# A change to a kernel

A Trainium2 kernel in raw Bass. Each change is traced through the code before it is run; then its result is given, and at the end why.

## The inputs

From the reference program:

~~~python
kernel_name = 'mk_cond_seq_d4_seqx_r8_38a781'
~~~

The reference program's inputs, by name, type and shape:

~~~text
x: float32 [32, 128, 144]
cond_1152: float32 [32, 144]
L0_cond_w_adaln: float32 [144, 864]
L0_cond_b_adaln: float32 [864]
L0_cond_w_qkv: float32 [144, 432]
L0_cond_b_qkv: float32 [432]
L0_cond_w_proj: float32 [144, 144]
L0_cond_b_proj: float32 [144]
L0_cond_w_gate: float32 [144, 4]
L0_cond_w1: float32 [4, 144, 576]
L0_cond_b1: float32 [4, 576]
L0_cond_w2: float32 [4, 576, 144]
L0_cond_b2: float32 [4, 144]
L1_cond_W_qkv: float32 [144, 432]
L1_cond_b_qkv: float32 [432]
L1_cond_W_proj: float32 [144, 144]
L1_cond_b_proj: float32 [144]
L1_cond_W_fc1: float32 [144, 576]
L1_cond_b_fc1: float32 [576]
L1_cond_W_fc2: float32 [576, 144]
L1_cond_b_fc2: float32 [144]
L1_cond_W_ada: float32 [144, 864]
L1_cond_b_ada: float32 [864]
L2_cond_g1: float32 [1]
L2_cond_g2: float32 [1]
L2_cond_qkv_w: float32 [432, 144]
L2_cond_qkv_b: float32 [432]
L2_cond_qg: float32 [1]
L2_cond_kg: float32 [1]
L2_cond_proj_w: float32 [144, 144]
L2_cond_proj_b: float32 [144]
L2_cond_fc1_w: float32 [576, 144]
L2_cond_fc1_b: float32 [576]
L2_cond_fc2_w: float32 [144, 576]
L2_cond_fc2_b: float32 [144]
L2_cond_ada_w: float32 [864, 144]
L2_cond_ada_b: float32 [864]
L3_cond_qkv_w: float32 [144, 432]
L3_cond_qkv_b: float32 [432]
L3_cond_proj_w: float32 [144, 144]
L3_cond_proj_b: float32 [144]
L3_cond_fc1_w: float32 [144, 576]
L3_cond_fc1_b: float32 [576]
L3_cond_fc2_w: float32 [576, 144]
L3_cond_fc2_b: float32 [144]
L3_cond_ada_w: float32 [144, 864]
L3_cond_ada_b: float32 [864]
~~~

## The kernel

This version passes the check below. Parts that the changes do not touch are left out, as marked.

~~~python
import math
from contextlib import ExitStack
import concourse.bass as bass
from concourse import mybir
F32 = mybir.dt.float32
F32R = mybir.dt.float32r
BF16 = mybir.dt.bfloat16
I32 = mybir.dt.int32
ALU = mybir.AluOpType
ACT = mybir.ActivationFunctionType
AX = mybir.AxisListType
B, T, C = 32, 128, 144
H, D = 16, 9
HID = 576
E = 4
L = 4
G = 4
NG = B // G
TG = G * T
CM = 128
CR_CH = C - CM
REM = 4 * CR_CH + 2
# ... lines 23 to 27 left out
TOK_V = [96, 48]
TOK_KS = KS + TB
MASK = -1e30
KT = HID // 128 + 1
TAIL = HID - 128 * (KT - 1)
VS = D + 1
VW = H * VS + 32
CR = 64
# ... lines 36 to 41 left out
def build(nc, io):
    ctx = ExitStack()
    with ctx:
        def sb(name, shape, dt=F32):
            return ctx.enter_context(nc.sbuf_tensor(name, shape, dt))
        def sem(name):
            return ctx.enter_context(nc.semaphore(name))
        X = sb("X", [T, B, C])
# ... lines 50 to 52 left out
        identb = sb("identb", [128, 128], BF16)
# ... lines 54 to 59 left out
        wqkv = sb("wqkv", [CM, L, 3 * C])
# ... lines 61 to 64 left out
        rqkv = sb("rqkv", [REM, L, 3 * C], F32R)
# ... lines 66 to 71 left out
        gbuf = sb("gbuf", [T, 2, G, C])
# ... lines 73 to 77 left out
        hT = sb("hT", [CM, 2, TG])
        hmod = sb("hmod", [REM - 2, TG])
        hhi = sb("hhi", [REM - 2, TG], F32R)
        hr = sb("hr", [REM, 2, TG], F32R)
# ... lines 82 to 84 left out
        negm = sb("negm", [T, 2, H], BF16)
        mT = sb("mT", [H, 2, T], BF16)
        prob = sb("prob", [T, 4, 512])
        V = sb("V", [T, 2, G, VW])
        OT = sb("OT", [128, 2, 512])
        rec = sb("rec", [T, 2, H])
        On = sb("On", [T, G, C])
        Onr = sb("Onr", [T, G, 4, CR_CH])
        OnT = sb("OnT", [CM, TG])
        ohi = sb("ohi", [REM - 2, TG], F32R)
        onr = sb("onr", [REM, TG], F32R)
        gx = sb("gx", [T, 2, 2, C])
# ... lines 97 to 105 left out
        ss = sb("ss", [T, G, 2 * H])
# ... lines 107 to 110 left out
        sq = hid_f[:, G * 2 * C:(G + 2) * 2 * C].rearrange("t (b n) -> t b n", b=2)
# ... lines 112 to 121 left out
        bank = [ctx.enter_context(nc.psum_tensor(f"bank{i}", [128, 512], F32)) for i in range(8)]
# ... lines 123 to 131 left out
        q_w, q_r = sem("q_w"), sem("q_r")
        q_vw, q_vr, q_mask = sem("q_vw"), sem("q_vr"), sem("q_mask")
        q_m = [sem("q_m0"), sem("q_m1")]
        q_g = [sem("q_g0"), sem("q_g1")]
        s_ada, s_ht, s_hr, s_qk, s_qt = sem("s_ada"), sem("s_ht"), sem("s_hr"), sem("s_qk"), sem("s_qt")
        s_v, s_sm, s_mt, s_st, s_pv = sem("s_v"), sem("s_sm"), sem("s_mt"), sem("s_st"), sem("s_pv")
        s_ot, s_otok, s_ont, s_onr, s_pj = sem("s_ot"), sem("s_otok"), sem("s_ont"), sem("s_onr"), sem("s_pj")
        s_fc1, s_y, s_lg, s_vt = sem("s_fc1"), sem("s_y"), sem("s_lg"), sem("s_vt")
        a_si, a_gt, a_ht, a_p1, a_qt = sem("a_si"), sem("a_gt"), sem("a_ht"), sem("a_p1"), sem("a_qt")
# ... lines 141 to 151 stand in the diff
        block = ctx.enter_context(nc.Block())
        chunks = [("qkv", l) for l in range(1)] + [("proj", 0), ("gate", 0)] + [("fc1", L - 1 + e) for e in range(E)]
# ... lines 154 to 157 left out
        SPLIT = {"qkv": rqkv, "proj": rproj, "fc1": rfc1}
        def qk_tiles(l):
            return TOK_ROWS if l == 3 else QK_ROWS
        def written(l, n):
            return 144 * (n + 1) if l < 3 else 144 * 24 + 192 * (n + 1 - 24)
        def read(l, n):
            return 192 * (n + 1) if l < 3 else 192 * 24 + 288 * (n + 1 - 24)
# ... lines 165 to 353 left out
        def _(pe):
# ... lines 355 to 357 left out
            def layer_mods(l):
# ... lines 359 to 371 left out
                for k, col in enumerate((2 * C, 5 * C)):
                    pe.matmul(bank[o + 2][0:B, C * k:C * k + C], si[:], ada[:, l, col:col + C], start=True, stop=False)
                    mm = pe.matmul(bank[o + 2][0:B, C * k:C * k + C], sir[:], adar[:, l, col:col + C],
                                   start=False, stop=True)
                mm.then_inc(s_ada, 1)
            def t_main(n1, p, o):
                pe.wait_ge(d_xn, CR + 4 * (n1 + 1))
                for b in range(G):
                    mm = pe.transpose(bank[o][:, T * b:T * b + T], xn[:, p, b, 0:CM], ident[:])
                mm.then_inc(s_ht, 1)
            def t_rem(n1, p, o):
                pe.wait_ge(d_xr, CR + n1 + 1)
                pe.sem_inc(alone, 1)
                for b in range(G):
# ... lines 386 to 409 stand in the diff
                    pe.matmul(out, rqkv[:, l, cols], hr[:, p, :], start=False, stop=True).then_inc(s_qk, 1)
            def values_t(p):
                for m, rows in enumerate(TOK_V):
                    cols = slice(2 * C + TOK_V[0] * m, 2 * C + TOK_V[0] * m + rows)
                    out = bank[3 + m][0:rows, :]
                    pe.matmul(out, wqkv[:, 3, cols], hT[:, p, :], start=True, stop=False)
                    pe.matmul(out, rqkv[:, 3, cols], hr[:, p, :], start=False, stop=True).then_inc(s_vt, 1)
            def values(l, p, q):
                if l == 3:
                    for i in range(H // 2):
                        mm = pe.transpose(bank[3 + q][:, G * D * i:G * D * i + G * D],
                                          vT[:, H // 2 * q + i:H * T:H], ident[0:G * D, 0:G * D])
                    mm.then_inc(s_v, 1)
                    return
                for b in (2 * q, 2 * q + 1):
                    out = bank[3 + q][:, C * (b % 2):C * (b % 2) + C]
                    pe.matmul(out, hT[:, p, T * b:T * b + T], wqkv[:, l, 2 * C:3 * C], start=True, stop=False)
                    mm = pe.matmul(out, hr[:, p, T * b:T * b + T], rqkv[:, l, 2 * C:3 * C], start=False, stop=True)
                mm.then_inc(s_v, 1)
            def operand(l, side, p, b, h, with_max):
# ... lines 430 to 433 left out
                return qk[64 * s:64 * s + TOK_KS + with_max, p, side].rearrange("r h t -> r (h t)")[:, at + h:at + H * T:H]
            def scores_for_max(l, u, b, p, c):
                pe.wait_ge(d_sm, CR + 4 * u + c - 1)
                for i in range(4):
                    h = 4 * c + i
                    mm = pe.matmul(bank[3 + c % 2][:, T * i:T * i + T], operand(l, 0, p, b, h, 0),
                                   operand(l, 1, p, b, h, 0), start=True, stop=True)
                mm.then_inc(s_sm, 1)
# ... lines 442 to 448 stand in the diff
                    mm = pe.matmul(bank[c % 2][:, T * i:T * i + T], operand(l, 1, p, b, h, 1),
                                   operand(l, 0, p, b, h, 1), start=True, stop=True)
# ... lines 451 to 482 stand in the diff
                    for b in (2 * q, 2 * q + 1):
                        out = bank[5 + 2 * q][:, C * (b % 2):C * (b % 2) + C]
                        pe.matmul(out, OnT[:, T * b:T * b + T], wproj[:, l, :], start=True, stop=False)
                        mm = pe.matmul(out, onr[:, T * b:T * b + T], rproj[:, l, :], start=False, stop=True)
                    mm.then_inc(s_pj, 1)
            def attention(l):
                n0, m0 = 8 * l, 16 * l
                if l == 0:
# ... lines 491 to 495 left out
                    pe.wait_ge(d_set, CR + 2)
                else:
                    pe.wait_ge(a_gelu, CR + fc1_base[l])
                    pe.wait_ge(d_gate, CR + 2 * m0)
                for g in range(2):
                    if g == 1:
                        pe.wait_ge(d_r1, CR + 3 * n0 + 3)
                        if l == 2:
# ... lines 504 to 510 stand in the diff
                    elif g == 0:
                        if l == 2:
                            pe.wait_ge(a_qt, CR + 4)
                        values(l, 0, 0)
                        values(l, 0, 1)
                if l == 3:
                    pe.wait_ge(a_vt, CR + 4)
                    pe.wait_ge(q_vr, 16)
# ... lines 519 to 522 left out
                pe.wait_ge(d_hm, CR + 4 * (m0 + 2))
                if l == 2:
                    pe.wait_ge(a_qt, CR + 8)
                pe.wait_ge(q_r, read(l, n0))
                for j in range(3):
                    for c in range(4):
                        scores_for_max(l, 4 * n0 + j, j, 0, c)
                    if j < 2 and l < 3:
# ... lines 531 to 552 stand in the diff
                                pe.wait_ge(q_m[j % 2], 16 * (2 * n + j // 2 + 1))
                            if j == 0 and c < 2 and nxt:
                                pe.wait_ge(d_r1, CR + 3 * (n + 1) + c + 1)
                            else:
                                pe.wait_ge(a_exp, CR + K - 1)
                            scores(l, K, j, p, c)
                            if j > 0 or c >= 2:
                                kk = 4 * j + c - 2
                                weigh(K - 2, 4 * n + kk // 4, kk // 4, p, kk % 4)
# ... lines 562 to 596 stand in the diff
                    step(2 * i, 0, True, True)
                    step(2 * i + 1, 1, True, True)
                step(6, 0, False, True)
                step(7, 1, False, False)
            def mlp(l):
                m0 = 16 * l + 8
# ... lines 603 to 609 left out
                def first(e, f0):
                    for m in range(KT):
                        rows = min(128, HID - 128 * m)
                        cols = slice(128 * m, 128 * m + rows)
# ... lines 614 to 622 left out
                def second(e, f0, y0, n1):
                    k = fc1_slot(l, e)
                    for q in range(2):
# ... lines 626 to 629 left out
                        for b in (2 * q, 2 * q + 1):
                            out = bank[5 + q][:, C * (b % 2):C * (b % 2) + C]
                            for t in range(KT):
# ... lines 633 to 635 left out
                                mm = pe.matmul(out, hid[0:rows, t, T * b:T * b + T], wfc2[0:rows, k, t, :],
                                               start=(t == 0), stop=(t == KT - 1))
                        mm.then_inc(s_y, 1)
                def gate_logits(p):
                    for b in range(G):
                        out = bank[7][:, E * b:E * b + E]
                        pe.matmul(out, hT[:, p, T * b:T * b + T], wgate[:], start=True, stop=False)
                        mm = pe.matmul(out, hr[0:REM - 2, p, T * b:T * b + T], rgate[:], start=False, stop=True)
# ... lines 644 to 667 left out
            pe.wait_ge(a_si, CR + 2)
            for l in range(L):
                layer_mods(l)
            for l in range(L):
                attention(l)
# ... lines 673 to 679 stand in the diff
                for b in range(G):
                    at = bass.ds(G * g + b, 1)
# ... lines 682 to 689 stand in the diff
                    act.activation(parts[0:rows, m, 0, :], bank[m][0:rows, :], ACT.Copy).then_inc(a_p1, 1)
            def values_t_out(n, q_reuse):
                for m, rows in enumerate(TOK_V):
                    act.wait_ge(s_vt, CR + 2 * (n - 24) + m + 1)
                    if m == 0 and q_reuse:
                        act.wait_ge(q_vw, 32 * (n - 24))
                    act.activation(vt[0:rows, m, :], bank[3 + m][0:rows, :], ACT.Copy).then_inc(a_vt, 1)
            def head_squares(n):
                for b, o in enumerate((0, 1, 3, 4)):
                    r = 4 * (n - 16) + b
                    act.wait_ge(s_qt, CR + r + 1)
                    act.wait_ge(d_ss, CR + r - 1)
                    act.activation(sq[:, b % 2, :], bank[o][:, 0:2 * C], ACT.Square).then_inc(a_sq, 1)
                    act.activation(qs[:, b, :], bank[o][:, 0:2 * C], ACT.Copy).then_inc(a_qt, 1)
            def values_out(l, n, p, q):
                act.wait_ge(s_v, CR + 2 * n + q + 1)
                if l == 3:
                    out = V[:, p, :, VS * H // 2 * q:VS * H // 2 * (q + 1)].rearrange("t b (h e) -> t b h e", e=VS)
                    act.activation(out[:, :, :, 0:D], bank[3 + q][:, 0:2 * C].rearrange("t (h b d) -> t b h d", b=G, d=D),
                                   ACT.Copy).then_inc(a_v, 1)
                    return
                out = V[:, p, 2 * q:2 * q + 2, 0:H * VS].rearrange("t b (h e) -> t b h e", e=VS)[:, :, :, 0:D]
                act.activation(out, bank[3 + q][:, 0:2 * C].rearrange("t (b h d) -> t b h d", b=2, h=H), ACT.Copy) \
                    .then_inc(a_v, 1)
            def attention(l):
                n0, m0 = 8 * l, 16 * l
# ... lines 716 to 721 stand in the diff
                    if l == 3:
                        values_t_out(n0 + g, g > 0)
# ... lines 724 to 733 stand in the diff
                        nb = 4 * n + j
                        for c in range(4):
                            K = 4 * nb + c
                            act.wait_ge(s_st, CR + K + 1)
# ... lines 738 to 759 stand in the diff
                step(6, 0, False, True)
                step(7, 1, False, False)
            def mlp(l):
# ... lines 763 to 768 stand in the diff
                    for e in range(E if l == 0 else 1):
                        f0 = fc1_base[l] + FC1_OF[l] * g + KT * e
                        y0 = y_base[l] + Y_OF[l] * g + 2 * e
                        for m in range(KT):
                            rows = min(128, HID - 128 * m)
# ... lines 774 to 776 left out
                            act.activation(hid[0:rows, m, :], bank[2 + m % 3][0:rows, :], func) \
# ... lines 778 to 783 stand in the diff
                step(6, 0, True)
                step(7, 1, False)
            act.wait_ge(q_c, 16 * 9)
            act.activation(si[:], si[:], ACT.Silu).then_inc(a_si, 1)
            act.activation(sir[0:CR_CH], sir[0:CR_CH], ACT.Silu).then_inc(a_si, 1)
            for l in range(L):
                act.wait_ge(s_ada, CR + l + 1)
                act.activation(gsb[:, l, :], bank[3 * (l % 2) + 2][0:B, 0:2 * C], ACT.Tanh if l == 2 else ACT.Copy) \
                    .then_inc(a_gt, 1)
            act.wait_ge(d_mod, CR + L)
            act.wait_ge(q_gs, 16 * L)
            for l in range(L):
                attention(l)
# ... lines 797 to 805 stand in the diff
                n = WIDTH[what]
                rows = REM - 2 if what == "gate" else REM
                dve.wait_ge(q_st[i % NST], sum((16 if chunks[x][0] == "gate" else 32) for x in range(i % NST, i + 1, NST)))
                st = stage[0:rows, i % NST, 0:n]
                out = rgate[:] if what == "gate" else SPLIT[what][:, k, :]
                dve.wait_ge(d_ws, CR + i)
                dve.tensor_copy(wtmp[0:rows, 0:n], st).then_inc(d_wa, 1)
                dve.wait_ge(d_wa, CR + i + 1)
# ... lines 814 to 827 left out
            def normalise(l, g, p, n1):
                dve.wait_ge(g_rs, CR + n1 + 1)
                dve.wait_ge(s_hr, CR + n1 - 1)
                for b in range(G):
                    x = X[:, bass.ds(G * g + b, 1), :].rearrange("t b c -> t (b c)")
                    if l == 2:
                        dve.tensor_scalar(xn[:, p, b, :], x, rstd[:, p, b:b + 1], None, ALU.mult) \
                            .then_inc(d_xn, 1)
                    else:
                        dve.tensor_scalar(xn[:, p, b, :], x, mv[:, p, b, 0:1], rstd[:, p, b:b + 1],
                                          ALU.subtract, ALU.mult).then_inc(d_xn, 1)
                dve.wait_ge(d_xn, CR + 4 * (n1 + 1))
                dve.tensor_copy(xr[:, p], xn[:, p, :, CM:C].unsqueeze(2).to_broadcast([T, G, 4, CR_CH])) \
                    .then_inc(d_xr, 1)
            def mod_rem(l, which, g, p, n1, o):
                dve.wait_ge(s_hr, CR + n1 + 1)
                dve.wait_ge(d_hr, CR + n1)
                for b in range(G):
                    at = bass.ds(G * g + b, 1)
# ... lines 847 to 860 stand in the diff
                    dve.tensor_tensor(res[r, m % 2, :], bank[m][r, :], parts[r, m, 0, :], ALU.subtract) \
# ... lines 862 to 873 stand in the diff
                    cnt[0] += 1
                    ins.then_inc(d_nw, 1)
                    dve.wait_ge(d_nw, CR + k0 + cnt[0])
                dve.wait_ge(d_ss, CR + 4 * (r + 1))
                s, y, t = (a[:].rearrange("t b h -> t (b h)") for a in (ss, rs, rt))
# ... lines 879 to 894 left out
            def head_max(l, u, up, c):
                dve.wait_ge(s_sm, CR + 4 * u + c + 1)
                if l < 3:
                    dve.wait_ge(s_mt, CR + u - 1)
                elif c == 0:
                    dve.wait_ge(q_m[up], head_max.count)
                dve.tensor_reduce(negm[:, up, 4 * c:4 * c + 4], bank[3 + c % 2][:].rearrange("q (h k) -> q h k", k=T),
                                  AX.X, ALU.max, negate=True).then_inc(d_sm, 1)
            def max_out(u, up):
# ... lines 904 to 910 stand in the diff
                    dve.wait_ge(s_otok, CR + nb + 1)
                    o = bank[7][:].rearrange("q (h e) -> q h e", e=32)
                    if b == 0:
                        dve.wait_ge(s_onr, CR + normed.n)
                    dve.reciprocal(rec[:, b % 2, :], o[:, :, D]).then_inc(d_rec, 1)
                    dve.wait_ge(d_rec, CR + nb + 1)
# ... lines 917 to 936 stand in the diff
                    dve.wait_ge(q_x1, 16)
                for j in range(3):
                    for c in range(4):
                        head_max.count = 16 * (2 * n0 + j // 2)
                        head_max(l, 4 * n0 + j, j % 2, c)
                    if j < 2 and l < 3:
                        max_out.count = 16 * (2 * n0 + j // 2)
                        max_out(4 * n0 + j, j % 2)
# ... lines 945 to 982 stand in the diff
                    step(2 * i + 1, 1, True, True)
# ... lines 984 to 1016 left out
            def mlp(l):
                m0 = 16 * l + 8
                def gated(src, q, n1, p):
                    dve.wait_ge(g_x, CR + 2 * n1 + q - 1)
                    dve.tensor_tensor(gx[:, q, :, :], src, gbuf[:, p, 2 * q:2 * q + 2, :], ALU.mult) \
                        .then_inc(d_gate, 1)
                def step(g, p, nxt, gates):
                    n1 = m0 + g
                    if nxt:
                        stats(l, 1, g + 1, 1 - p, n1 + 1)
                        normalise(l, g + 1, 1 - p, n1 + 1)
                    if l == 0:
# ... lines 1029 to 1034 stand in the diff
                        for e in range(E):
                            for q in range(2):
                                dve.wait_ge(s_y, CR + y0 + 2 * e + q + 1)
                                if e:
                                    dve.wait_ge(d_y, CR + y0 + 2 * e + q - 1)
# ... lines 1040 to 1052 left out
                    else:
                        dve.wait_ge(q_g[p], gates)
                        for q in range(2):
                            dve.wait_ge(s_y, CR + y0 + q + 1)
                            gated(bank[5 + q][:, 0:2 * C].rearrange("t (b c) -> t b c", b=2), q, n1, p)
# ... lines 1058 to 1063 stand in the diff
                step(6, 0, True, 16 * (8 * l + 8))
                step(7, 1, False, 16 * (8 * l + 8))
            def replicate(l):
                dve.wait_ge(q_ada[l], 48)
                dve.wait_ge(s_ada, CR + l - 1)
                for a, src in ((0, ada[:, l, :]), (1, adar[:, l, :])):
                    rows = src.shape[0]
# ... lines 1071 to 1114 left out
        def _(pool):
# ... lines 1116 to 1139 left out
            def part3(l, n):
                for m, rows in enumerate(qk_tiles(l)):
                    r = slice(0, rows)
                    pool.wait_ge(d_p2, CR + 3 * n + m + 1)
                    pool.tensor_tensor(parts[r, m, 2, :], res[r, m % 2, :], parts[r, m, 1, :], ALU.subtract) \
                        .then_inc(g_p3, 1)
            def add_to_x(g, n1):
                for q in range(2):
                    pool.wait_ge(d_gate, CR + 2 * n1 + q + 1)
                    x = X[:, bass.ds(G * g + 2 * q, 2), :]
                    pool.tensor_tensor(x, x, gx[:, q, :, :], ALU.add).then_inc(g_x, 1)
            def attention(l):
                n0, m0 = 8 * l, 16 * l
# ... lines 1153 to 1160 stand in the diff
                    part3(l, n0 + g)
                with pool.Fori(0, 3) as i:
# ... lines 1163 to 1166 left out
            def mlp(l):
                m0 = 16 * l + 8
# ... lines 1169 to 1254 left out
~~~

## The check

Each version is built for the chip and then run in the instruction-level simulator with its race detector on. The run must end, and the outputs must be finite and agree with the reference within bounds. A version can fail by a data race, a semaphore race, a deadlock, NaN or inf, wrong values, a read of memory that it has not written, or a refusal by the build. The simulator fills memory that was never written with NaN and refuses most reads of bytes that still belong to an earlier tile.

## Change 1, to the kernel above

~~~diff
--- before.py
+++ after.py
@@ -141,11 +141,11 @@
         a_sq, a_exp, a_v, a_ot, a_ont = sem("a_sq"), sem("a_exp"), sem("a_v"), sem("a_ot"), sem("a_ont")
         a_gelu, a_vt = sem("a_gelu"), sem("a_vt")
         d_set, d_wa, d_ws, d_mod, d_stat = sem("d_set"), sem("d_wa"), sem("d_ws"), sem("d_mod"), sem("d_stat")
-        d_mv, d_xn, d_hm, d_ha, d_hr = sem("d_mv"), sem("d_xn"), sem("d_hm"), sem("d_ha"), sem("d_hr")
+        d_mv, d_xn, d_hm, a_ha, d_hr = sem("d_mv"), sem("d_xn"), sem("d_hm"), sem("a_ha"), sem("d_hr")
         d_r1, d_p2, d_sm, d_mt, d_rec = sem("d_r1"), sem("d_p2"), sem("d_sm"), sem("d_mt"), sem("d_rec")
-        d_on, d_oa, d_onr, d_gate, d_ss = sem("d_on"), sem("d_oa"), sem("d_onr"), sem("d_gate"), sem("d_ss")
+        d_on, a_oa, d_onr, d_gate, d_ss = sem("d_on"), sem("a_oa"), sem("d_onr"), sem("d_gate"), sem("d_ss")
         d_nw, d_qn, d_top, d_cw, d_y = sem("d_nw"), sem("d_qn"), sem("d_top"), sem("d_cw"), sem("d_y")
-        d_rep, d_xr, d_ox = sem("d_rep"), sem("d_xr"), sem("d_ox")
+        d_rep, d_xr, a_ox = sem("d_rep"), sem("d_xr"), sem("a_ox")
         g_zero, g_set, g_ra, g_rb, g_rc = sem("g_zero"), sem("g_set"), sem("g_ra"), sem("g_rb"), sem("g_rc")
         g_rd, g_rs, g_p3, g_x, g_ew = sem("g_rd"), sem("g_rs"), sem("g_p3"), sem("g_x"), sem("g_ew")
         alone = sem("alone")
@@ -386,24 +386,28 @@
                     mm = pe.transpose(bank[o][0:REM - 2, T * b:T * b + T],
                                       xr[:, p, b].rearrange("t r c -> t (r c)"), ident[:])
                 mm.then_inc(s_hr, 1)
-            def q_and_k(l, n, n1, p):
+            def q_and_k_by_token(l, n, n1, p):
                 pe.wait_ge(a_ht, CR + 4 * (n1 + 1))
                 pe.wait_ge(d_hr, CR + n1 + 1)
+                for b, o in enumerate((0, 1, 3, 4)):
+                    pe.matmul(bank[o][:, 0:2 * C], hT[:, p, T * b:T * b + T], wqkv[:, l, 0:2 * C],
+                              start=True, stop=False)
+                    pe.matmul(bank[o][:, 0:2 * C], hr[:, p, T * b:T * b + T], rqkv[:, l, 0:2 * C],
+                              start=False, stop=True).then_inc(s_qt, 1)
+            def q_and_k(l, n, n1, p, tiles):
                 if l == 2:
-                    for b, o in enumerate((0, 1, 3, 4)):
-                        pe.matmul(bank[o][:, 0:2 * C], hT[:, p, T * b:T * b + T], wqkv[:, l, 0:2 * C],
-                                  start=True, stop=False)
-                        pe.matmul(bank[o][:, 0:2 * C], hr[:, p, T * b:T * b + T], rqkv[:, l, 0:2 * C],
-                                  start=False, stop=True).then_inc(s_qt, 1)
                     pe.wait_ge(a_qt, CR + 4 * (n - 16 + 1))
                     pe.wait_ge(d_qn, CR + 8 * (n - 16 + 1))
-                    for m in range(3):
+                    for m in tiles:
                         for b in range(G):
                             mm = pe.transpose(bank[m][0:QK_ROWS[m], T * b:T * b + T],
                                               qs[:, b, 108 * m:108 * m + QK_ROWS[m]], ident[:])
                         mm.then_inc(s_qk, 1)
                     return
-                for m, rows in enumerate(qk_tiles(l)):
+                pe.wait_ge(a_ht, CR + 4 * (n1 + 1))
+                pe.wait_ge(d_hr, CR + n1 + 1)
+                for m in tiles:
+                    rows = qk_tiles(l)[m]
                     cols = slice(qk_tiles(l)[0] * m, qk_tiles(l)[0] * m + rows)
                     out = bank[m][0:rows, :]
                     pe.matmul(out, wqkv[:, l, cols], hT[:, p, :], start=True, stop=False)
@@ -442,7 +446,7 @@
             def turn_max(u, up):
                 pe.wait_ge(d_sm, CR + 4 * (u + 1))
                 pe.wait_ge(d_mt, CR + u)
-                pe.transpose(bank[5][:].bitcast(BF16)[0:H, 0:T], negm[:, up, :], identb[:]).then_inc(s_mt, 1)
+                pe.transpose(bank[7][:].bitcast(BF16)[0:H, 0:T], negm[:, up, :], identb[:]).then_inc(s_mt, 1)
             def scores(l, K, b, p, c):
                 for i in range(4):
                     h = 4 * c + i
@@ -451,32 +455,36 @@
                 mm.then_inc(s_st, 1)
             def weigh(K, nb, b, p, c):
                 pe.wait_ge(a_exp, CR + K + 1)
+                if c % 2 == 0:
+                    pe.wait_ge(a_ot, CR + 2 * nb - 1 + c // 2)
+                if c == 2 and b == 0:
+                    pe.wait_ge(d_gate, CR + weigh.gates)
                 if c == 0:
-                    pe.wait_ge(a_ot, CR + nb)
                     if b == 0:
                         pe.wait_ge(d_onr, CR + weigh.n)
                 for i in range(4):
                     h = 4 * c + i
-                    mm = pe.matmul(bank[6][32 * i:32 * i + 32, T * c:T * c + T], V[:, p, b, VS * h:VS * h + 32],
+                    mm = pe.matmul(bank[6 - c // 2][32 * i:32 * i + 32, T * (c % 2):T * (c % 2) + T], V[:, p, b, VS * h:VS * h + 32],
                                    prob[:, c, T * i:T * i + T], start=True, stop=True)
                 mm.then_inc(s_pv, 1)
             def to_tokens(nb, par):
-                pe.wait_ge(a_ot, CR + nb + 1)
+                pe.wait_ge(a_ot, CR + 2 * (nb + 1))
                 pe.wait_ge(d_on, CR + nb)
                 for c in range(4):
                     mm = pe.transpose(bank[7][:, T * c:T * c + T], OT[:, par, T * c:T * c + T], ident[:])
                 mm.then_inc(s_otok, 1)
-            def project(l, n, n1):
+            def turn_back(n):
                 pe.wait_ge(d_on, CR + 4 * (n + 1))
                 for b in range(G):
                     mm = pe.transpose(bank[7][:, T * b:T * b + T], On[:, b, 0:CM], ident[:])
                 mm.then_inc(s_ont, 1)
-                pe.wait_ge(d_ox, CR + n + 1)
+                pe.wait_ge(a_ox, CR + n + 1)
                 pe.sem_inc(alone, 1)
                 for b in range(G):
                     mm = pe.transpose(bank[6][0:REM - 2, T * b:T * b + T],
                                       Onr[:, b].rearrange("t r c -> t (r c)"), ident[:])
                 mm.then_inc(s_onr, 1)
+            def project(l, n):
                 pe.wait_ge(a_ont, CR + n + 1)
                 pe.wait_ge(d_onr, CR + n + 1)
                 for q in range(2):
@@ -504,7 +512,9 @@
                             pe.wait_ge(a_v, CR + 2 * (n0 + 1))
                     t_main(m0 + g, g, 2)
                     t_rem(m0 + g, g, 5)
-                    q_and_k(l, n0 + g, m0 + g, g)
+                    if l == 2:
+                        q_and_k_by_token(l, n0 + g, m0 + g, g)
+                    q_and_k(l, n0 + g, m0 + g, g, range(3))
                     if l == 3:
                         pe.wait_ge(a_vt, CR + 2 * g)
                         values_t(g)
@@ -531,22 +541,9 @@
                         turn_max(4 * n0 + j, j)
                 def step(g, p, f1, nxt):
                     n, n1 = n0 + g, m0 + g
-                    weigh.n = n
+                    weigh.n, weigh.gates = n, 2 * n1
                     for j in range(G):
                         nb = 4 * n + j
-                        if j == 0:
-                            pe.wait_ge(d_gate, CR + 2 * n1)
-                        if l < 3 and (j < 2 or nxt):
-                            turn_max(nb + 2, j % 2)
-                        if j == 1 and nxt:
-                            pe.wait_ge(q_r, read(l, n + 1))
-                        if j == 2 and f1:
-                            pe.wait_ge(d_r1, CR + 3 * (n + 2))
-                            t_main(n1 + 2, p, 2)
-                        if j == 3 and f1:
-                            if l < 3:
-                                pe.wait_ge(d_mt, CR + nb + 3)
-                            t_rem(n1 + 2, p, 5)
                         for c in range(4):
                             K = 4 * nb + c
                             if c == 0:
@@ -562,35 +559,58 @@
                             if j == 0:
                                 scores_for_max(l, nb + 3, 3, p, c)
                             elif nxt:
+                                if j == 1 and c == 0:
+                                    pe.wait_ge(q_r, read(l, n + 1))
                                 scores_for_max(l, nb + 3, j - 1, 1 - p, c)
+                            if c == 2 and l < 3 and (j < 2 or nxt):
+                                if j == 0:
+                                    pe.wait_ge(d_gate, CR + 2 * n1)
+                                elif j > 1:
+                                    pe.wait_ge(d_on, CR + nb - 1)
+                                turn_max(nb + 2, j % 2)
+                            if j == 1 and c == 1 and f1:
+                                pe.wait_ge(d_r1, CR + 3 * (n + 2))
+                                t_rem(n1 + 2, p, 2)
+                            if j == 2 and c == 2 and f1:
+                                pe.wait_ge(d_hm, CR + 4 * (n1 + 3))
+                                t_main(n1 + 2, p, 2)
                             if c == 3 and j > 0:
+                                if l < 3 and (j < 2 or nxt):
+                                    pe.wait_ge(d_mt, CR + nb + 3)
+                                elif l == 3 and j == 1:
+                                    pe.wait_ge(d_gate, CR + 2 * n1)
                                 to_tokens(nb - 1, (j - 1) % 2)
                     for c in (2, 3):
                         weigh(16 * n + 12 + c, 4 * n + 3, 3, p, c)
-                    if f1:
-                        pe.wait_ge(a_exp, CR + 16 * (n + 1))
-                        if l == 2:
-                            pe.wait_ge(d_sm, CR + 4 * (4 * n + 7))
-                        q_and_k(l, n + 2, n1 + 2, p)
                     if nxt:
                         pe.wait_ge(d_sm, CR + 4 * (4 * n + 7))
-                        if l == 3:
-                            if f1:
-                                values_t(p)
-                                pe.wait_ge(a_vt, CR + 2 * (n - 24 + 3))
-                                pe.sem_inc(alone, 1)
-                            pe.wait_ge(q_vr, 16 * (n - 24 + 2))
+                        if l == 2 and f1:
+                            pe.wait_ge(a_exp, CR + 16 * (n + 1))
+                            q_and_k_by_token(l, n + 2, n1 + 2, p)
+                            pe.wait_ge(a_qt, CR + 4 * (n - 16 + 3))
+                        if l < 3:
+                            values(l, 1 - p, 0)
+                            values(l, 1 - p, 1)
+                        elif f1:
+                            values_t(p)
+                    to_tokens(4 * n + 3, 1)
+                    if f1 and l != 2:
+                        pe.wait_ge(a_exp, CR + 16 * (n + 1))
+                        q_and_k(l, n + 2, n1 + 2, p, range(2))
+                    if nxt and l == 3:
+                        if f1:
+                            pe.wait_ge(a_vt, CR + 2 * (n - 24 + 3))
                             pe.sem_inc(alone, 1)
-                        if l == 2 and f1:
-                            pe.wait_ge(a_qt, CR + 4 * (n - 16 + 3))
+                        pe.wait_ge(q_vr, 16 * (n - 24 + 2))
+                        pe.sem_inc(alone, 1)
                         values(l, 1 - p, 0)
                         values(l, 1 - p, 1)
-                    to_tokens(4 * n + 3, 1)
-                    if f1:
-                        pe.wait_ge(d_hm, CR + 4 * (n1 + 3))
-                    if l < 3:
-                        pe.wait_ge(d_mt, CR + (4 * n + (6 if nxt else 4)))
-                    project(l, n, n1)
+                    turn_back(n)
+                    if f1 and l != 2:
+                        q_and_k(l, n + 2, n1 + 2, p, range(2, 3))
+                    project(l, n)
+                    if f1 and l == 2:
+                        q_and_k(l, n + 2, n1 + 2, p, range(3))
                     if nxt:
                         pe.wait_ge(a_v, CR + 2 * (n + 2))
                 with pe.Fori(0, 3) as i:
@@ -673,7 +693,8 @@
                 mlp(l)
         @block.scalar
         def _(act):
-            for x in (a_si, a_gt, a_ht, a_p1, a_qt, a_sq, a_exp, a_v, a_ot, a_ont, a_gelu, a_vt):
+            for x in (a_si, a_gt, a_ht, a_p1, a_qt, a_sq, a_exp, a_v, a_ot, a_ont, a_gelu, a_vt, a_ha, a_oa,
+                      a_ox):
                 act.sem_inc(x, CR)
             def mod_main(l, which, g, p, n1, o):
                 act.wait_ge(s_ht, CR + n1 + 1)
@@ -682,8 +703,13 @@
                     act.activation(hT[:, p, T * b:T * b + T], bank[o][:, T * b:T * b + T], ACT.Identity,
                                    scale=modm[:, l, 2 * which + 1, at], bias=modm[:, l, 2 * which, at]) \
                         .then_inc(a_ht, 1)
-            def part1(l, n, q_reuse):
-                for m, rows in enumerate(qk_tiles(l)):
+            def round_rem(n1):
+                act.wait_ge(d_hm, CR + 4 * (n1 + 1))
+                act.wait_ge(d_hr, CR + n1)
+                act.activation(hhi[:], hmod[:], ACT.Copy).then_inc(a_ha, 1)
+            def part1(l, n, q_reuse, tiles=range(3)):
+                for m in tiles:
+                    rows = qk_tiles(l)[m]
                     act.wait_ge(s_qk, CR + 3 * n + m + 1)
                     if m == 0 and q_reuse:
                         act.wait_ge(q_w, written(l, n - 1))
@@ -716,6 +742,7 @@
                 scale = 3.0 if l == 2 else float(D) ** -0.5
                 for g in range(2):
                     mod_main(l, 0, g, g, m0 + g, 2)
+                    round_rem(m0 + g)
                     if l == 2:
                         head_squares(n0 + g)
                     part1(l, n0 + g, n0 + g > 0)
@@ -724,10 +751,11 @@
                     if g == (l == 3):
                         values_out(l, n0, 0, 0)
                         values_out(l, n0, 0, 1)
-                def out_of_bank6(nb, par):
-                    act.wait_ge(s_pv, CR + 4 * (nb + 1))
+                def weighed_out(nb, par, half):
+                    act.wait_ge(s_pv, CR + 4 * nb + 2 * half + 2)
                     act.wait_ge(s_otok, CR + nb - 1)
-                    act.activation(OT[:, par, :], bank[6][:], ACT.Copy).then_inc(a_ot, 1)
+                    cols = slice(2 * T * half, 2 * T * half + 2 * T)
+                    act.activation(OT[:, par, cols], bank[6 - half][:, 0:2 * T], ACT.Copy).then_inc(a_ot, 1)
                 def step(g, p, f1, nxt):
                     n, n1 = n0 + g, m0 + g
                     for j in range(G):
@@ -738,22 +766,36 @@
                             act.wait_ge(s_pv, CR + K - 3)
                             act.activation(prob[:, c, :], bank[c % 2][:], ACT.Exp, scale=scale) \
                                 .then_inc(a_exp, 1)
+                            if j > 0 and c % 2 == 0:
+                                weighed_out(nb - 1, (j - 1) % 2, c // 2)
                             if j == 2 and c == 3 and f1:
                                 mod_main(l, 0, g + 2, p, n1 + 2, 2)
-                            if j > 0 and c == 2:
-                                out_of_bank6(nb - 1, (j - 1) % 2)
-                    out_of_bank6(4 * n + 3, 1)
-                    if f1:
-                        if l == 2:
-                            head_squares(n + 2)
-                        part1(l, n + 2, True)
-                        if l == 3:
-                            values_t_out(n + 2, True)
-                    if nxt:
+                            if j == 1 and c == 3 and f1:
+                                round_rem(n1 + 2)
+                    weighed_out(4 * n + 3, 1, 0)
+                    weighed_out(4 * n + 3, 1, 1)
+                    if f1 and l == 2:
+                        head_squares(n + 2)
+                    if nxt and l < 3:
+                        values_out(l, n + 1, 1 - p, 0)
+                        values_out(l, n + 1, 1 - p, 1)
+                    if f1 and l == 3:
+                        values_t_out(n + 2, True)
+                    act.wait_ge(d_on, CR + 4 * (n + 1))
+                    act.activation(Onr[:], On[:, :, CM:C].unsqueeze(2).to_broadcast([T, G, 4, CR_CH]), ACT.Copy) \
+                        .then_inc(a_ox, 1)
+                    if f1 and l != 2:
+                        part1(l, n + 2, True, range(2))
+                    if nxt and l == 3:
                         values_out(l, n + 1, 1 - p, 0)
                         values_out(l, n + 1, 1 - p, 1)
                     act.wait_ge(s_ont, CR + n + 1)
                     act.activation(OnT[:], bank[7][:], ACT.Copy).then_inc(a_ont, 1)
+                    act.wait_ge(s_onr, CR + n + 1)
+                    act.wait_ge(d_onr, CR + n)
+                    act.activation(ohi[:], bank[6][0:REM - 2, :], ACT.Copy).then_inc(a_oa, 1)
+                    if f1:
+                        part1(l, n + 2, True, range(3) if l == 2 else range(2, 3))
                 with act.Fori(0, 3) as i:
                     step(2 * i, 0, True, True)
                     step(2 * i + 1, 1, True, True)
@@ -763,6 +805,7 @@
                 m0 = 16 * l + 8
                 func = ACT.Gelu if l == 3 else ACT.Gelu_apprx_tanh
                 mod_main(l, 1, 0, 0, m0, 0)
+                round_rem(m0)
                 if l == 0:
                     act.wait_ge(d_ws, CR + len(chunks) + 1)
                 def step(g, p, nxt):
@@ -778,6 +821,7 @@
                                 .then_inc(a_gelu, 1)
                         if e == 0 and nxt:
                             mod_main(l, 1, g + 1, 1 - p, m0 + g + 1, 0)
+                            round_rem(m0 + g + 1)
                 with act.Fori(0, 3) as i:
                     step(2 * i, 0, True)
                     step(2 * i + 1, 1, True)
@@ -797,9 +841,8 @@
                 mlp(l)
         @block.vector
         def _(dve):
-            for x in (d_set, d_wa, d_ws, d_mod, d_stat, d_mv, d_xn, d_hm, d_ha, d_hr, d_r1, d_p2, d_sm, d_mt,
-                      d_rec, d_on, d_oa, d_onr, d_gate, d_ss, d_nw, d_qn, d_top, d_cw, d_y, d_rep, d_xr,
-                      d_ox):
+            for x in (d_set, d_wa, d_ws, d_mod, d_stat, d_mv, d_xn, d_hm, d_hr, d_r1, d_p2, d_sm, d_mt, d_rec,
+                      d_on, d_onr, d_gate, d_ss, d_nw, d_qn, d_top, d_cw, d_y, d_rep, d_xr):
                 dve.sem_inc(x, CR)
             def split_chunk(i):
                 what, k = chunks[i]
@@ -847,14 +890,13 @@
                     dve.tensor_scalar(hmod[:, T * b:T * b + T], bank[o][0:REM - 2, T * b:T * b + T],
                                       modr[:, l, 2 * which + 1, at], modr[:, l, 2 * which, at], ALU.mult, ALU.add) \
                         .then_inc(d_hm, 1)
-                dve.wait_ge(d_hm, CR + 4 * (n1 + 1))
-                dve.tensor_copy(hhi[:], hmod[:]).then_inc(d_ha, 1)
-                dve.wait_ge(d_ha, CR + n1 + 1)
+            def split_rem(p, n1):
+                dve.wait_ge(a_ha, CR + n1 + 1)
                 dve.scalar_tensor_tensor(hr[0:REM - 2, p, :], hhi[:].bitcast(F32), masks[0:REM - 2, 0:1], hmod[:],
                                          ALU.mult, ALU.add).then_inc(d_hr, 1)
-            def parts23(l, n):
-                for m, rows in enumerate(qk_tiles(l)):
-                    r = slice(0, rows)
+            def parts23(l, n, tiles=range(3)):
+                for m in tiles:
+                    r = slice(0, qk_tiles(l)[m])
                     i = 3 * n + m
                     dve.wait_ge(a_p1, CR + i + 1)
                     dve.wait_ge(g_p3, CR + (i - 1 if m else i))
@@ -862,12 +904,13 @@
                         .then_inc(d_r1, 1)
                     dve.wait_ge(d_r1, CR + i + 1)
                     dve.tensor_copy(parts[r, m, 1, :], res[r, m % 2, :]).then_inc(d_p2, 1)
+            def head_sums(n):
+                for b in range(G):
+                    dve.wait_ge(a_sq, CR + 4 * (n - 16) + b + 1)
+                    dve.tensor_reduce(ss[:, b, :], sq[:, b % 2, :].rearrange("t (h d) -> t h d", d=D), AX.X, ALU.add) \
+                        .then_inc(d_ss, 1)
             def head_norms(n):
                 r = n - 16
-                for b in range(G):
-                    dve.wait_ge(a_sq, CR + 4 * r + b + 1)
-                    dve.tensor_reduce(ss[:, b, :], sq[:, b % 2, :].rearrange("t (h d) -> t h d", d=D), AX.X, ALU.add) \
-                        .then_inc(d_ss, 1)
                 k0 = 15 * r
                 cnt = [0]
                 def link(ins):
@@ -904,7 +947,7 @@
                 dve.wait_ge(s_mt, CR + u + 1)
                 if not isinstance(u, int) or u >= 2:
                     dve.wait_ge(q_m[up], max_out.count)
-                dve.tensor_copy(mT[:, up, :], bank[5][:].bitcast(BF16)[0:H, 0:T]).then_inc(d_mt, 1)
+                dve.tensor_copy(mT[:, up, :], bank[7][:].bitcast(BF16)[0:H, 0:T]).then_inc(d_mt, 1)
             def attention(l):
                 n0, m0 = 8 * l, 16 * l
                 def normed(nb, b):
@@ -917,20 +960,20 @@
                     dve.tensor_tensor(On[:, b, :].rearrange("q (h d) -> q h d", d=D), o[:, :, 0:D],
                                       rec[:, b % 2, :].unsqueeze(2).to_broadcast([T, H, D]), ALU.mult) \
                         .then_inc(d_on, 1)
-                def add_back(n, n1, p):
-                    dve.wait_ge(q_g[p], add_back.count)
-                    for q in range(2):
-                        dve.wait_ge(s_pj, CR + 2 * n + q + 1)
-                        dve.wait_ge(g_x, CR + 2 * n1 + q - 1)
-                        dve.tensor_tensor(gx[:, q, :, :], bank[5 + 2 * q][:, 0:2 * C].rearrange("t (b c) -> t b c", b=2),
-                                          gbuf[:, p, 2 * q:2 * q + 2, :], ALU.mult).then_inc(d_gate, 1)
+                def add_back(n, n1, p, q):
+                    dve.wait_ge(s_pj, CR + 2 * n + q + 1)
+                    dve.wait_ge(g_x, CR + 2 * n1 + q - 1)
+                    dve.tensor_tensor(gx[:, q, :, :], bank[5 + 2 * q][:, 0:2 * C].rearrange("t (b c) -> t b c", b=2),
+                                      gbuf[:, p, 2 * q:2 * q + 2, :], ALU.mult).then_inc(d_gate, 1)
                 for g in range(2):
                     stats(l, 0, g, g, m0 + g)
                 for g in range(2):
                     normalise(l, g, g, m0 + g)
                 for g in range(2):
                     mod_rem(l, 0, g, g, m0 + g, 5)
+                    split_rem(g, m0 + g)
                     if l == 2:
+                        head_sums(n0 + g)
                         head_norms(n0 + g)
                     parts23(l, n0 + g)
                 if l == 0:
@@ -945,38 +988,44 @@
                 def step(g, p, f1, nxt):
                     n, n1 = n0 + g, m0 + g
                     normed.n = n
-                    add_back.count = 16 * (8 * l + (g - p) // 2 + 1) if isinstance(g, int) else 16 * (8 * l + step.i + 1)
+                    gates = 16 * (8 * l + (g - p) // 2 + 1) if isinstance(g, int) else 16 * (8 * l + step.i + 1)
                     for j in range(G):
                         nb = 4 * n + j
                         head_max.count = 16 * (2 * n + (j + 1) // 2 + 1)
-                        if l < 3 and (j < 2 or nxt):
-                            max_out.count = 16 * (2 * n + (j + 2) // 2)
-                            max_out(nb + 2, j % 2)
                         for c in range(4):
                             if j == 0 or nxt:
                                 head_max(l, nb + 3, (j + 3) % 2, c)
-                            if j == 0 and c == 1 and f1:
+                            if j == 0 and c == 0 and f1:
                                 stats(l, 0, g + 2, p, n1 + 2)
-                        if j == 1 and f1:
-                            normalise(l, g + 2, p, n1 + 2)
-                        if j > 0:
-                            normed(nb - 1, j - 1)
-                    if f1:
-                        mod_rem(l, 0, g + 2, p, n1 + 2, 5)
-                        if l == 2:
-                            head_norms(n + 2)
-                        parts23(l, n + 2)
+                            if j == 0 and c == 3 and f1:
+                                normalise(l, g + 2, p, n1 + 2)
+                            if j == 1 and c == 2 and f1:
+                                mod_rem(l, 0, g + 2, p, n1 + 2, 2)
+                            if j == 2 and c == 0 and f1:
+                                split_rem(p, n1 + 2)
+                            if c == 2 and l < 3 and (j < 2 or nxt):
+                                max_out.count = 16 * (2 * n + (j + 2) // 2)
+                                max_out(nb + 2, j % 2)
+                            if j > 1 and c == 1:
+                                normed(nb - 2, j - 2)
+                    normed(4 * n + 2, 2)
+                    if f1 and l == 2:
+                        head_sums(n + 2)
                     normed(4 * n + 3, 3)
-                    dve.wait_ge(d_on, CR + 4 * (n + 1))
-                    dve.tensor_copy(Onr[:], On[:, :, CM:C].unsqueeze(2).to_broadcast([T, G, 4, CR_CH])) \
-                        .then_inc(d_ox, 1)
+                    if f1 and l != 2:
+                        parts23(l, n + 2, range(1))
                     dve.wait_ge(s_onr, CR + n + 1)
-                    dve.wait_ge(s_pj, CR + 2 * n)
-                    dve.tensor_copy(ohi[:], bank[6][0:REM - 2, :]).then_inc(d_oa, 1)
-                    dve.wait_ge(d_oa, CR + n + 1)
+                    dve.wait_ge(a_oa, CR + n + 1)
                     dve.scalar_tensor_tensor(onr[0:REM - 2, :], ohi[:].bitcast(F32), masks[0:REM - 2, 0:1],
                                              bank[6][0:REM - 2, :], ALU.mult, ALU.add).then_inc(d_onr, 1)
-                    add_back(n, n1, p)
+                    if f1 and l != 2:
+                        parts23(l, n + 2, range(1, 3))
+                    dve.wait_ge(q_g[p], gates)
+                    for q in range(2):
+                        add_back(n, n1, p, q)
+                    if f1 and l == 2:
+                        head_norms(n + 2)
+                        parts23(l, n + 2)
                 with dve.Fori(0, 3) as i:
                     step.i = i
                     step(2 * i, 0, True, True)
@@ -1029,6 +1078,7 @@
                         top2(g, p)
                     if nxt:
                         mod_rem(l, 1, g + 1, 1 - p, n1 + 1, 1)
+                        split_rem(1 - p, n1 + 1)
                     y0 = y_base[l] + Y_OF[l] * g
                     if l == 0:
                         dve.wait_ge(d_gate, CR + 2 * n1)
@@ -1058,6 +1108,7 @@
                 stats(l, 1, 0, 0, m0)
                 normalise(l, 0, 0, m0)
                 mod_rem(l, 1, 0, 0, m0, 1)
+                split_rem(0, m0)
                 with dve.Fori(0, 3) as i:
                     for p in range(2):
                         step(2 * i + p, p, True, 16 * (8 * l + 4 + i + 1))
@@ -1153,8 +1204,11 @@
                 def step(g, p, f1):
                     if f1:
                         norm_factor(l, 0, p, m0 + g + 2)
+                        if l != 2:
+                            part3(l, n0 + g + 2)
+                    add_to_x(g, m0 + g)
+                    if f1 and l == 2:
                         part3(l, n0 + g + 2)
-                    add_to_x(g, m0 + g)
                 for g in range(2):
                     norm_factor(l, 0, g, m0 + g)
                 for g in range(2):
~~~

### Trace

1. The diff, in order:
- Semaphores: `d_ha`, `d_oa`, `d_ox` become `a_ha`, `a_oa`, `a_ox`, raised by ScalarE.
- PE: `q_and_k_by_token` is split off and `q_and_k` takes `tiles`. `turn_max` moves from bank 5 to bank 7.
- PE: `weigh` uses bank 6 for c 0,1 and bank 5 for c 2,3, and `a_ot` counts 2 per block. `project` is split into `turn_back` and `project`. In `step`, `t_rem` precedes `t_main`, both in bank 2, and the tail is reordered.
- ACT: `round_rem`, `weighed_out` halves, the Onr and `ohi` copies, `part1` in pieces.
- DVE: `split_rem`, `head_sums`, `parts23` in pieces, `max_out` from bank 7, `normed` later, `add_back` per q.
- MLP: `round_rem`/`split_rem` added. Pool: `part3` after `add_to_x` when l is 2.

2. Counts of `a_ot`. ACT raises it once per half. Block nb=0: half 0 gives 1, half 1 gives 2. `weigh` waits for `2 * nb - 1 + c // 2`: nb=1 c=0 needs 1, c=2 needs 2. At nb=127 c=0 needs 253, half 0 of block 126. `to_tokens(nb)` waits for 2(nb+1), both halves. OT reuse: `act.wait_ge(s_otok, CR + nb - 1)` covers `to_tokens(nb-2)`. This closes.

3. Does ACT stall on its halves? At j=1, c=0 ACT waits for s_pv 4(nb-1)+2, raised at PE j=0, c=3. At c=2 it waits for 4(nb-1)+4, raised by `weigh` at PE j=1, c=1. PE needs `a_ot` 2nb-1 at c=2, raised after ACT's c=0 exp. No cycle.

4. Bank 5. Readers are `weighed_out` half 1 and `add_back` q=0. For b=0, c=2, `pe.wait_ge(d_gate, CR + weigh.gates)` with gates=2*n1 covers the previous projection. Project q=0 follows `to_tokens(4n+3)`, which waited for both halves. The prologue's `t_rem` in bank 5 is covered by d_hm 4(m0+2). Closed.

5. Bank 6. `turn_back` writes it after that same a_ot wait. ACT reads it for `ohi`, DVE reads it after `a_oa`, and the next `weigh` with b=0 waits for d_onr n. Closed.

6. Bank 7, the most crowded. At j=0, c=2 `turn_max` waits for d_gate 2*n1. At j=1 its previous bank content is mT's, read by d_mt nb+2. At c=3 `pe.wait_ge(d_mt, CR + nb + 3)` precedes `to_tokens(nb-1)`. At j=2, d_on nb-1 says `normed(nb-2)` has read the tokens; DVE issues it at j=2, c=1, before `max_out` at c=2. At j=3 the same. Layer 3 has no `turn_max` and waits for d_gate at j=1. In step 7, j=2 and 3 have no `turn_max`. `turn_back` waits for d_on 4(n+1), project q=1 for a_ont. The prologue's `turn_max` follows the d_gate 2*m0 wait for l>0. Closed.

7. Bank 2. `t_rem` at j=1, c=1 waits for d_r1 3(n+2), so tile 2 of group n+1 has been read by ACT and DVE. `t_main` waits for d_hm 4(n1+3). Tile 2 of group n+2 waits for a_ht and d_hr. For l=2 that wait sits in `q_and_k_by_token`, which runs first. Closed.

8. Swapped `t_rem`/`t_main`: `normalise` waits only for s_hr N-1. Could xn[:, p] be rewritten under `t_main(N-2)`? That transpose is two steps old, and DVE has since waited for s_sm raised by later PE work. The Trainium skill states that matmuls complete in program order. Closed.

9. hmod, hhi, hr. `round_rem(N)` waits for d_hm 4(N+1) and d_hr N. `split_rem` waits for a_ha N+1, and `mod_rem` for d_hr N before rewriting hmod. hr[:, p] was last read for group n, before step n's s_sm values. Closed. DVE's RAW on hmod passes through ACT's wait.

10. Layer 3: `values_t(p)` now precedes `q_and_k`, which holds the a_ht and d_hr waits. Unordered? `split_rem` sits at DVE j=2, c=0, and PE has waited for d_sm 4(4n+7), raised at j=3, c=3. `mod_main` sits after ACT's exp at j=2, c=3, and `weigh` of the last tile waited for a_exp 16n+16, a later ACT instruction. The Trainium skill describes the ScalarE and VectorE queues as strict FIFO, and each increment comes with a completed instruction. Ordering rests on that engine order, so it closes.

11. On, Onr, OnT. ACT copies the On tail after d_on 4(n+1). The next `normed` b=0 waits for s_onr n+1, raised after PE waited for a_ox. Onr is rewritten after ACT itself waited for s_onr. OnT is rewritten after s_ont n+1, later than project(n-1) on PE. onr is rewritten after `add_back` waited for s_pj. ohi waits for d_onr n. Closed.

12. Tail, l=0 or 1. PE: values, `to_tokens(4n+3)`, tiles 0,1, `turn_back`, tile 2, project. ACT: halves, `values_out`, Onr, `part1` 0,1, OnT, ohi, `part1` 2. DVE: `normed` 2 and 3, `parts23` 0, onr, `parts23` 1,2, `add_back`. Tile 0 needs s_qk 3(n+2)+1, PE's before `turn_back`; a_ox needs only d_on; onr needs a_oa, behind `part1` 1, which needs only PE. Tile 2's `part1` has no need of project. Pool's `part3` then `add_to_x` matches. No cycle.

13. Tail, l=2. `head_squares` needs d_ss from `head_sums`, which stands before `normed(4n+3)`, while PE waits for a_qt before `to_tokens(4n+3)`. The placement avoids the cycle. `head_norms` and `parts23` follow `add_back`; PE issues the transposes after project, and Pool adds first. `head_norms` keeps its d_ss 4(r+1) wait. Closed.

14. Tail, l=3. PE waits for a_vt, then q_vr 16(n-22), group n+1's load, before `turn_back` and tile 2. ACT's `values_t_out` precedes the Onr copy and matches PE. If the unseen DMA program placed that load behind group n+2's tile 2 store there would be a cycle; those lines are left out, and nothing printed shows it.

15. Banks 3 and 4: d_sm 4(4n+7) frees them, a_vt separates values_t from values, and a_v 2(n+2) closes the step. Masks: `head_max(nb+3)` now precedes `max_out(nb+2)`, but uses the other negm slot and waits for s_mt nb+2. Closed.

16. MLP. ACT's `round_rem` waits for DVE's `mod_rem`, which needs s_hr and, in layer 0, `top2`. DVE does it before its s_y waits. PE's order there is left out; a late `t_rem` would stall ACT, but no printed line shows one.

17. Operands. ACT writes F32R hhi and ohi on 64 partitions from SBUF or PSUM; `sir`, fed to the same matmuls as `adar`, is already written by ACT. The Onr copy has three free dims. The new semaphores get their CR offset in ACT's own loop.

18. Forecast: no printed line gives a fault. The riskiest new access is `values_t` reading hT and hr ahead of `q_and_k`, closed by the d_sm 4(4n+7) wait and the a_exp wait in `weigh`. The remaining risk is a cycle through the unseen DMA or MLP order.

Verdict before the run: it passes the check (chance of passing: 77 in 100).

### Result

The version passed the check.

## Why change 1 passed

A near version failed with a data race:

~~~text
PsumBankConflict: PSUM bank conflict (core 0): Activation READ(bank6) and the earlier PE WRITE(bank6) both use PSUM bank 6, partitions 0-31, and nothing orders them: the earlier instruction is PE instruction #212 and engine Activation is only synchronized with PE instructions through #211.
Prior Instruction I-1940 :  PE Matmult wait:S[a_ot]>=R[PE_tmp_1937] out=[dt.float32@bank6_set+256:[[512, 32], [1, 128]]] in=[dt.float32@prob_set+1024:[[2048, 128], [1, 128]], dt.float32@V_set+80:[[1536, 128], [1, 32]]] start_tensor_calc=True stop_tensor_calc=True tile_size=(128, 32) tile_position=(0, 0) 
[cut]
~~~

From that version to this one (the hunks that bear on the fault; 4 others are left out):

~~~diff
--- before.py
+++ after.py
@@ -447,5 +447,5 @@
                 pe.wait_ge(d_sm, CR + 4 * (u + 1))
                 pe.wait_ge(d_mt, CR + u)
-                pe.transpose(bank[5][:].bitcast(BF16)[0:H, 0:T], negm[:, up, :], identb[:]).then_inc(s_mt, 1)
+                pe.transpose(bank[7][:].bitcast(BF16)[0:H, 0:T], negm[:, up, :], identb[:]).then_inc(s_mt, 1)
             def scores(l, K, b, p, c):
                 for i in range(4):
@@ -458,4 +458,6 @@
                 if c % 2 == 0:
                     pe.wait_ge(a_ot, CR + 2 * nb - 1 + c // 2)
+                if c == 2 and b == 0:
+                    pe.wait_ge(d_gate, CR + weigh.gates)
                 if c == 0:
                     if b == 0:
@@ -463,5 +465,5 @@
                 for i in range(4):
                     h = 4 * c + i
-                    mm = pe.matmul(bank[6][32 * i:32 * i + 32, T * c:T * c + T], V[:, p, b, VS * h:VS * h + 32],
+                    mm = pe.matmul(bank[6 - c // 2][32 * i:32 * i + 32, T * (c % 2):T * (c % 2) + T], V[:, p, b, VS * h:VS * h + 32],
                                    prob[:, c, T * i:T * i + T], start=True, stop=True)
                 mm.then_inc(s_pv, 1)
@@ -540,5 +542,5 @@
                 def step(g, p, f1, nxt):
                     n, n1 = n0 + g, m0 + g
-                    weigh.n = n
+                    weigh.n, weigh.gates = n, 2 * n1
                     for j in range(G):
                         nb = 4 * n + j
@@ -561,16 +563,21 @@
                                     pe.wait_ge(q_r, read(l, n + 1))
                                 scores_for_max(l, nb + 3, j - 1, 1 - p, c)
-                            if j == 0 and c == 0:
-                                pe.wait_ge(d_gate, CR + 2 * n1)
-                            if c == 0 and l < 3 and (j < 2 or nxt):
+                            if c == 2 and l < 3 and (j < 2 or nxt):
+                                if j == 0:
+                                    pe.wait_ge(d_gate, CR + 2 * n1)
+                                elif j > 1:
+                                    pe.wait_ge(d_on, CR + nb - 1)
                                 turn_max(nb + 2, j % 2)
+                            if j == 1 and c == 1 and f1:
+                                pe.wait_ge(d_r1, CR + 3 * (n + 2))
+                                t_rem(n1 + 2, p, 2)
                             if j == 2 and c == 2 and f1:
-                                pe.wait_ge(d_r1, CR + 3 * (n + 2))
+                                pe.wait_ge(d_hm, CR + 4 * (n1 + 3))
                                 t_main(n1 + 2, p, 2)
-                            if j == 3 and c == 1 and f1:
-                                if l < 3:
+                            if c == 3 and j > 0:
+                                if l < 3 and (j < 2 or nxt):
                                     pe.wait_ge(d_mt, CR + nb + 3)
-                                t_rem(n1 + 2, p, 5)
-                            if c == 3 and j > 0:
+                                elif l == 3 and j == 1:
+                                    pe.wait_ge(d_gate, CR + 2 * n1)
                                 to_tokens(nb - 1, (j - 1) % 2)
                     for c in (2, 3):
@@ -749,9 +752,9 @@
                         values_out(l, n0, 0, 0)
                         values_out(l, n0, 0, 1)
-                def out_of_bank6(nb, par, half):
+                def weighed_out(nb, par, half):
                     act.wait_ge(s_pv, CR + 4 * nb + 2 * half + 2)
                     act.wait_ge(s_otok, CR + nb - 1)
                     cols = slice(2 * T * half, 2 * T * half + 2 * T)
-                    act.activation(OT[:, par, cols], bank[6][:, cols], ACT.Copy).then_inc(a_ot, 1)
+                    act.activation(OT[:, par, cols], bank[6 - half][:, 0:2 * T], ACT.Copy).then_inc(a_ot, 1)
                 def step(g, p, f1, nxt):
                     n, n1 = n0 + g, m0 + g
@@ -944,5 +948,5 @@
                 if not isinstance(u, int) or u >= 2:
                     dve.wait_ge(q_m[up], max_out.count)
-                dve.tensor_copy(mT[:, up, :], bank[5][:].bitcast(BF16)[0:H, 0:T]).then_inc(d_mt, 1)
+                dve.tensor_copy(mT[:, up, :], bank[7][:].bitcast(BF16)[0:H, 0:T]).then_inc(d_mt, 1)
             def attention(l):
                 n0, m0 = 8 * l, 16 * l
@@ -991,18 +996,20 @@
                             if j == 0 or nxt:
                                 head_max(l, nb + 3, (j + 3) % 2, c)
-                            if c == 0 and l < 3 and (j < 2 or nxt):
+                            if j == 0 and c == 0 and f1:
+                                stats(l, 0, g + 2, p, n1 + 2)
+                            if j == 0 and c == 3 and f1:
+                                normalise(l, g + 2, p, n1 + 2)
+                            if j == 1 and c == 2 and f1:
+                                mod_rem(l, 0, g + 2, p, n1 + 2, 2)
+                            if j == 2 and c == 0 and f1:
+                                split_rem(p, n1 + 2)
+                            if c == 2 and l < 3 and (j < 2 or nxt):
                                 max_out.count = 16 * (2 * n + (j + 2) // 2)
                                 max_out(nb + 2, j % 2)
-                            if j == 0 and c == 1 and f1:
-                                stats(l, 0, g + 2, p, n1 + 2)
-                            if j == 1 and c == 3 and f1:
-                                normalise(l, g + 2, p, n1 + 2)
-                            if j == 3 and c == 2 and f1:
-                                mod_rem(l, 0, g + 2, p, n1 + 2, 5)
                             if j > 1 and c == 1:
                                 normed(nb - 2, j - 2)
-                    if f1:
-                        split_rem(p, n1 + 2)
                     normed(4 * n + 2, 2)
+                    if f1 and l == 2:
+                        head_sums(n + 2)
                     normed(4 * n + 3, 3)
                     if f1 and l != 2:
~~~

ScalarE now empties a block's weighed output in two halves, starting after only half of it is written. `weighed_out` with half 0 waits for `s_pv` 4nb+2, so tiles c=0 and 1 are done while PE may already be writing c=2.

PE's wait for c=2 is `2 * nb - 1 + c // 2` = 2nb. That means both halves of block nb-1 are out and says nothing about half 0 of block nb. Nothing orders the c=2 write with the half 0 read.

In the near version both stood in bank 6, in disjoint columns. Its message names an ACT read of bank 6 against a PE write at `bank6_set+256`. Column 256 is T*2, so c=2, and partitions 0-31 are i=0. The reader is likely half 0 of the same block, since the message prints only the PE instruction.

Here `bank[6 - c // 2]` puts c=2 and 3 in bank 5, and `bank[6 - half]` reads them there. The waits then match per bank: c=0 of block nb+1 needs 2nb+1, half 0 of nb, and c=2 of block nb needs 2nb, half 1 of nb-1.

Bank 5 is freed by moving `turn_max` to bank 7 and the in-step `t_rem` to bank 2. The wait on `weigh.gates` covers the earlier `add_back`. The rule, that two engines conflict by bank and quadrant whatever the columns, comes from the message and the Trainium skill's PSUM page.

The trace in hindsight. The forecast was right. Steps 2, 4 and 5 carry it: the `a_ot` counts and the owners of banks 5 and 6. They do not say why the halves need separate banks: the c=2 write is unordered with the half 0 read of the same block. Step 18 names `values_t` as the riskiest access instead.

Step 4 is false in "Readers are `weighed_out` half 1 and `add_back` q=0". The prologue's `mod_rem` and the MLP's `gated(bank[5 + q]...)` also read bank 5. The latter is covered by `d_gate` 2*n1, for instance 64 at l=2, g=0.

Steps 14 and 16 leave cycles open on left-out DMA and MLP lines. The pass settles those in the simulator; a chip run is not run.

To carry over. When a PSUM evacuation is split so that one engine reads the first half while PE writes the second, check that the halves lie in different banks, or that a wait orders them, because disjoint columns of one bank and quadrant still conflict.
